# A change to a kernel

A Trainium2 kernel in raw Bass. Each change is traced through the code before it is run; then its result is given, and at the end why.

## The inputs

From the reference program:

~~~python
kernel_name = 'mk_gnn_preln_d4_gnn_r8_5c631a'
~~~

The reference program's inputs, by name, type and shape:

~~~text
x: float32 [12500, 64]
src: int32 [200000]
dst: int32 [200000]
edge_attr_64: float32 [200000, 64]
edge_weight: float32 [200000]
edge_weight_n2: float32 [200000]
L0_gnn_msg_W1: float32 [192, 64]
L0_gnn_msg_b1: float32 [64]
L0_gnn_msg_W2: float32 [64, 64]
L0_gnn_msg_b2: float32 [64]
L0_gnn_upd_W1: float32 [128, 64]
L0_gnn_upd_b1: float32 [64]
L0_gnn_upd_W2: float32 [64, 64]
L0_gnn_upd_b2: float32 [64]
L1_gnn_W: float32 [64, 64]
L1_gnn_b: float32 [64]
L1_gnn_deg_coeff: float32 [2]
L1_gnn_coeff_param: float32 [3]
L1_gnn_scale_param: float32 [1]
L2_gnn_W1_l: float32 [64, 64]
L2_gnn_b1_l: float32 [64]
L2_gnn_W1_r: float32 [64, 64]
L2_gnn_W2_l: float32 [64, 64]
L2_gnn_b2_l: float32 [64]
L2_gnn_W2_r: float32 [64, 64]
L3_gnn_attn_w: float32 [128, 1]
L3_gnn_lin_w: float32 [64, 128]
L3_gnn_lin_b: float32 [64]
~~~

## The kernel

This version passes the check below. Parts that the changes do not touch are left out, as marked.

~~~python
from contextlib import ExitStack
import concourse.bass as bass
from concourse import mybir
P = 128
D = 64
TPC = 8
CE = P * TPC
U = 8
LEAD = 4
HOTS = 4
KEPT = 2
KRING = 6
# ... lines 13 to 36 left out
        self.sem, self.before = sem, 0
    def at(self, g):
        return self.before + g + 1
def gnn_kernel(nc, a, out):
# ... lines 41 to 43 left out
    C = -(-E // CE)
# ... lines 45 to 56 left out
    with ExitStack() as ctx:
# ... lines 58 to 126 left out
        ps = ctx.enter_context(nc.psum_tensor("ps", [P, 8, 512], F32))
# ... lines 128 to 505 left out
                    after(pe, "hT", g)
                    if take == "msg":
                        after(pe, "pre", g, -2 if not isinstance(g, int) or g + 2 < NG else -(NG - 1 - g))
                        after(pe, "wh", g, 1)
                        done(paired_products(pe, hT[s], "att", D, FIRST), "own")
                        return
                    after(pe, {None: "dst_row", "sage2": "row"}.get(take, "kept"), g, 1)
                    n, m = {None: ("upd", D), "prop": ("r1", D), "sage1": ("r2", D), "sage2": ("own", SPAN)}[take]
                    done(paired_products(pe, hT[s], n, m, SECOND), "own")
                def p_src(pe, g, s, turn):
                    after(pe, "src_row", g, 1)
                    done(paired_products(pe, hT[s], "src", D, FIRST), "src")
                def p_dst(pe, g, s, turn):
                    after(pe, "kept", g)
                    done(paired_products(pe, hT[s], "dst", D, SECOND), "dst")
                rowsrc = pair("rowsrc", [P, GT, D]) if take is None else None
                src_of["rowsrc"] = rowsrc
                made = locals()
                def groups(eng, plan):
                    def iteration(i, k, hi):
                        for lag, f in plan:
                            s = k - lag
                            if s < hi and not (isinstance(i, int) and i * 2 + s < 0):
                                f(eng, i * 2 + s, s % 2, i + (s // 2 + 1))
                    for k in range(6):
                        iteration(k // 2, k % 2, 2)
                    with loop(eng, 3, NG // 2) as i:
                        for k in range(2):
                            iteration(i, k, 2)
                    for k in range(2, 2 + max(lag for lag, _ in plan)):
                        iteration(NG // 2 - 1, k, 2)
                block = scratch.enter_context(nc.Block())
                sync_plan = [(rows[k][4], store(k)) for k in range(len(rows))] + ([(1, beside)] if beside else [])
                @block.sync
                def _(sp):
                    if early:
                        early(sp, after)
                    if sync_plan:
                        groups(sp, sync_plan)
                    for k in range(len(rows)):
                        for s in range(2):
                            sp.wait_ge(out_sem[k][s], outs[k] + 16 * (NG // 2))
                @block.vector
                def _(dve):
                    groups(dve, [(lag, made["v_" + f]) for lag, f in plan["v"]])
                @block.scalar
                def _(act):
                    if plan["a"]:
                        groups(act, [(lag, made["a_" + f]) for lag, f in plan["a"]])
                @block.tensor
                def _(pe):
                    groups(pe, [(lag, made["p_" + f]) for lag, f in plan["p"]])
                if take in ("prop", "sage1", "sage2"):
                    @block.gpsimd
                    def _(pool):
                        for g in range(NG):
                            nodes = slice(g * (GT * P), (g + 1) * (GT * P))
                            if take != "prop":
                                after(pool, "sums", g)
                            done(pool.memset(acc[0:TOP, nodes], 0.0), "zeroed")
                            if take == "sage2":
                                done(pool.memset(acc[TOP:TOP + 1, nodes], NEG), "no_max")
            for k in range(len(rows)):
                outs[k] += 16 * (NG // 2)
            for n in used:
                steps[n].before += NG
        s_acc0 = sem("acc_zeroed")
        gathered = [sem(f"gathered{k}") for k in range(U)]
        stored = [sem(f"kept_stored{k}") for k in range(KRING)]
        s_const, n_const = sem("constant_columns"), [0]
        s_next = sem("next_bases")
        s_kept = sem("columns_kept")
        n_next = [0]
        def zero_records():
            half = REC0 + 3300
            with nc.Block() as block:
                @block.vector
                def _(dve):
                    dve.memset(acc[:, REC0:half], 0.0).then_inc(s_acc0, 1)
                @block.gpsimd
                def _(pool):
                    pool.memset(acc[:, half:REC1], 0.0).then_inc(s_acc0, 1)
                    pool.memset(acc[:, DST0:DST1], 0.0).then_inc(s_acc0, 1)
        node_ps = ps[:, 1, 0:C]
        def weights_ps(b):
            return ps[:, 1, 256 + 32 * b:256 + 32 * (b + 1)].rearrange("p (k j) -> p k j", j=TPC)
        def move_bases(dve, to_start):
            if to_start:
                dve.tensor_copy(base_bc[:], base0[:]).then_inc(s_next, 1)
            else:
                dve.tensor_scalar(base_bc[:], base_bc[:], float(P), float(N), ALU.add, ALU.min).then_inc(s_next, 1)
            dve.drain()
            dve.tensor_copy(base_i[:], base_bc[0:1, :]).then_inc(s_next, 1)
            dve.tensor_scalar(node_of[:], base_bc[:], iota_p1[:, 0:1], -1.0, ALU.add, ALU.add).then_inc(s_next, 1)
            dve.tensor_scalar(node_ps, base_bc[:], iota_p1[:, 0:1], -1.0, ALU.add, ALU.add).then_inc(s_next, 1)
            dve.drain()
        def edge_pass(name, stages, src_table, cols, bufs, programs, rows_user, oh_user="sums", win_user="pre",
                      last_stage="acc", win_table=None, wcols=0, wroom=0, edges=False, by_row=None, pe_turns=U, oht=F32, kept=0, paces=()):
            with ExitStack() as scope:
                S = {n: scope.enter_context(nc.semaphore(f"{name}_{n}")) for n in stages.split()}
                loaded = [scope.enter_context(nc.semaphore(f"{name}_loaded{k}")) for k in range(2)]
                row_in = [scope.enter_context(nc.semaphore(f"{name}_row{k}")) for k in range(2 if by_row is not None else 0)]
                kept_in = [scope.enter_context(nc.semaphore(f"{name}_kept{h}")) for h in range(U if kept else 0)]
                FETCHED = TPC - kept
                def buf(n, shape, dt=F32, k=2):
                    return [scope.enter_context(nc.sbuf_tensor(f"{name}_{n}{i}", shape, dt)) for i in range(k)]
                B = {"G": buf("G", [P, TPC, cols], k=U), "idx": buf("idx", [P, TPC], I32, k=U),
                     "OH": buf("OH", [P, TPC, P], k=HOTS), "drel": buf("drel", [P, TPC])}
                if win_table is not None:
                    B["win"], B["OHT"] = buf("win", [P, wcols + wroom]), buf("OHT", [P, TPC, P], oht)
                if edges:
                    B["edge"] = buf("edge", [P, TPC, D])
                if by_row is not None:
                    B["row"] = buf("row", [P, CE], I16)
                for n, shape, dt, k in bufs:
                    B[n] = buf(n, shape, dt, k)
                load_inc = 16 * ((win_table is not None) + edges)
                with nc.Block() as block:
                    @block.vector
                    def _(dve):
                        if "msg" in B:
                            for m in B["msg"]:
                                dve.memset(m[:, :, D:D + 1], 1.0).then_inc(s_const, 1)
                            n_const[0] += len(B["msg"])
                            dve.wait_ge(s_const, n_const[0])
                        dve.tensor_copy(ps[:, 0, 0:P], iota_f[:]).then_inc(s_const, 1)
                        n_const[0] += 1
                        dve.wait_ge(s_const, n_const[0])
                        move_bases(dve, True)
                rounds = nc.values_load(rounds_i[0:1, 0:1], min_val=1, max_val=NT)
                with nc.Fori(0, rounds) as r:
                    def at(c, back=0):
                        return c + (1 + U - back)
                    def chunks(eng, *stages, per=U):
                        def iteration(i, k, hi):
                            for lag, body in stages:
                                s = k - lag
                                if s < hi and not (isinstance(i, int) and i * per + s < 0):
                                    body((i * per) + s, s % per, i + (s // per + 1), isinstance(i, int) and i * per + s == C - 1)
                        unrolled = -(-max(lag for lag, _ in stages) // per) or 1
                        for k in range(unrolled * per):
                            iteration(k // per, k % per, per)
                        with loop(eng, unrolled, C // per) as i:
                            for k in range(per):
                                iteration(i, k, per)
                        for k in range(C % per + max(lag for lag, _ in stages)):
                            iteration(C // per, k, C % per)
                    def wait_gather(eng, h, turn):
                        if kept:
                            eng.wait_ge(kept_in[h], turn * 16)
                        eng.wait_ge(gathered[h], turn * (16 * FETCHED))
                    def wait_loads(eng, h, turn, per=U):
                        eng.wait_ge(loaded[h % 2], turn * (per // 2 * load_inc) + (h // 2 + 1 - per // 2) * load_inc)
                    def wait_row(eng, h, turn):
                        eng.wait_ge(row_in[h % 2], turn * (U // 2 * 16) + (h // 2 + 1 - U // 2) * 16)
                    K = dict(wait_row=wait_row, S=S, B=B, at=at, rows_user=rows_user, oh_user=oh_user, wait_gather=wait_gather, wait_loads=wait_loads, chunks=chunks)
                    def run(eng, key, per=U):
                        chunks(eng, *[(lag, lambda c, h, turn, last, f=f: f(K, eng, c, h, turn)) for lag, f in programs[key]], per=per)
                    def gather(eng, c, h, turn):
                        eng.wait_ge(S[rows_user], at(c, U))
                        eng.wait_ge(S["idx"], at(c))
                        hold(eng)
                        for j in range(FETCHED):
                            if j % 2 == 0 and paces[j // 2]:
                                user, back = paces[j // 2]
                                if not (isinstance(c, int) and at(c, back) <= 0):
                                    eng.wait_ge(S[user], at(c, back))
# ... lines 673 to 750 left out
        def row_one_hot(K, dve, c, h, turn, user, beside_gathers):
            S, B, at, b = K["S"], K["B"], K["at"], h % 2
            K["wait_row"](dve, h, turn)
            dve.wait_ge(S[user], at(c, 2))
            if beside_gathers:
                dve.tensor_tensor(B["OHT"][b][:].rearrange("p j n -> p (j n)"), B["row"][b][:], node_ps[:, bass.ds(c, 1)].broadcast_to([P, CE]), ALU.is_equal).then_inc(S["oht"], 1)
            else:
                dve.tensor_scalar(B["OHT"][b][:].rearrange("p j n -> p (j n)"), B["row"][b][:], node_of[:, bass.ds(c, 1)], None, ALU.is_equal).then_inc(S["oht"], 1)
# ... lines 759 to 771 left out
        def msg_dve_split(K, dve, c, h, turn):
# ... lines 773 to 775 left out
            row_one_hot(K, dve, c, h, turn, "pre", True)
# ... lines 777 to 1537 left out
                                pe.wait_ge(chunk_in[k], (i + 1) * (16 * TPC))
                            for part in range(3):
                                ins = pe.matmul(ps[0:D, 7, SB:SB + P], chunk_rows[k][:, j, part * D:(part + 1) * D], chunk_oh[k][:, j // 2, :, j % 2],
                                                start=(j == 0 and part == 0), stop=(j == TPC - 1 and part == 2))
                            if j == TPC - 1:
                                ins.then_inc(S["csum"], 1)
                        def act_take(act, i, s):
                            g, q, n, m = place(i, s)
                            act.wait_ge(S["gathered"], n + 1)
                            need(act, S["summed"], n - RING + 1)
                            act.activation(G[s % RING][:, 0:m, :], ps[:, s % RING, 0:m * 3 * D].rearrange("p (c n) -> p c n", c=m), ACT.Copy).then_inc(S["taken"], 1)
                        def pe_gather(pe, i, s):
                            g, q, n, m = place(i, s)
                            nb, ring, b, w = batch(i, s)
                            if q % BATCH == 0:
                                pe.wait_ge(S["ohT"], nb + 1)
                            need(pe, S["taken"], n - RING + 1)
                            for c in range(m):
                                at = (q % BATCH * 2 + c) * P
                                for half in range(2):
                                    ins = pe.matmul(ps[:, s % RING, c * 3 * D:(c + 1) * 3 * D], ohT[b][:, half, at:at + P], T[:, 2 * (2 * q + c) + half, 0:3 * D],
                                                    start=(half == 0), stop=(half == 1))
                            ins.then_inc(S["gathered"], 1)
                        def pe_sum(pe, i, s):
                            g, q, n, m = place(i, s)
                            pe.wait_ge(S["taken"], n + 1)
                            pe.wait_ge(S["ohd"], n + 1)
                            if q == 0:
                                need(pe, S["red"], g - 1)
                            for c in range(m):
                                for half in range(2):
                                    ins = pe.matmul(ps[:, 5 + s // STEPS, half * 3 * D:(half + 1) * 3 * D], ohd[s % RING][:, c, half * P:(half + 1) * P], G[s % RING][:, c, :],
                                                    start=(q == 0 and c == 0 and half == 0), stop=(q == STEPS - 1 and c == m - 1), skip_group_check=True)
                            ins.then_inc(S["summed"], 1)
                        def pe_turn(pe, i, s):
                            g, q, n, m = place(i, s)
                            if q != STEPS - 1:
                                return
                            pe.wait_ge(S["red"], g + 1)
                            need(pe, S["added"], g)
                            pe.wait_ge(S["cadd"], g + 1)
                            hold(pe)
                            for half in range(2):
                                ins = pe.transpose(ps[0:D, 7, half * P:(half + 1) * P], red[s // STEPS][:, half, :], ident[:])
                            ins.then_inc(S["turned"], 1)
                        with nc.Block() as block:
                            @block.sync
                            def _(sp):
                                with nc.allow_non_contiguous_dma("rows for every partition"):
                                    flow(sp, (0, sp_load))
                            @block.vector
                            def _(dve):
                                flow(dve, (0, dve_one_hots), (18, dve_chunk), (11, dve_reduce), (21, dve_add), (33, dve_chunk_add))
                                dve.drain()
                                next_slots(dve, 12)
                                move_bases(dve, False)
                            @block.scalar
                            def _(act):
                                flow(act, (0, act_take))
                            @block.gpsimd
                            def _(pool):
                                pool_chunks(pool)
                            @block.tensor
                            def _(pe):
                                flow(pe, (0, pe_gather), (2, pe_sum), (16, pe_turn), (23, pe_chunk))
                        with nc.Block() as block:
                            @block.gpsimd
                            def _(pool):
                                for q in chunk_in:
                                    pool.wait_ge(q, XG // 2 * (16 * TPC))
                                pool.inc_swdge_sem(chunk_in, [XG // 2 * (16 * TPC)] * 2, mode="sub")
                            @block.sync
                            def _(sp):
                                for s in [*S.values(), *rows_in, *cols_in, s_held]:
                                    sp.sem_clear(s)
                    build_slots(name + "_next", rebuild, 1, False)
        def soft_act_prep(K, act, c, h, turn):
            S, B, at, b = K["S"], K["B"], K["at"], h % 2
            act.wait_ge(S["oht"], at(c))
            act.wait_ge(S["top"], at(c, 2))
# ... lines 1618 to 1624 stand in the diff
            act.activation(B["ab"][b][:], B["ab"][b][:], ACT.Exp).then_inc(S["ratio"], 1)
        def soft_act_ex(K, act, c, h, turn):
            S, B, at, b = K["S"], K["B"], K["at"], h % 2
            act.wait_ge(S["e4"], at(c))
            act.activation(weights_ps(b)[:, 2], B["e"][b][:, 3], ACT.Exp).then_inc(S["ex"], 1)
        def soft_pe_spread(K, pe, c, h, turn):
            S, B, at, b = K["S"], K["B"], K["at"], h % 2
            pe.wait_ge(S["lo"], at(c))
            pe.wait_ge(S["oht"], at(c))
            pe.wait_ge(S["joined"], at(c, 1))
            for j in range(TPC):
                ins = pe.matmul(ps[:, 4, 6 * j:6 * j + 6], B["OHT"][b][:, j, :], B["parts"][b][:], start=True, stop=True)
            ins.then_inc(S["spread"], 1)
        def soft_pe_peaks(K, pe, c, h, turn):
            S, B, at, b = K["S"], K["B"], K["at"], h % 2
            pe.wait_ge(S["peak"], at(c))
            pe.wait_ge(S["top_row"], at(c, 1))
            pe.matmul(ps[0:TOP + 1, 5, b * P:(b + 1) * P], B["win"][b][:, 1:2].broadcast_to([P, TOP + 1]), ident[:], start=True, stop=True).then_inc(S["peaks"], 1)
        def soft_pe_scores(K, pe, c, h, turn):
            S, B, at, b = K["S"], K["B"], K["at"], h % 2
            K["wait_gather"](pe, h, turn)
            pe.wait_ge(S["top"], at(c, 1))
            for j in range(TPC):
                ins = pe.transpose(banks(2)[:, j, :], B["G"][h][:, j, D + 1:D + 2].broadcast_to([P, P]), ident[:])
            ins.then_inc(S["scores"], 1)
        def ratios(b):
            return ps[0:D + 1, 6 + b, P:3 * P]
        def soft_pe_ratio(K, pe, c, h, turn):
            S, B, at, b = K["S"], K["B"], K["at"], h % 2
            pe.wait_ge(S["ratio"], at(c))
            pe.wait_ge(S["acc"], at(c, 2))
            pe.matmul(ratios(b), ones65[:], B["ab"][b][:], start=True, stop=True).then_inc(S["rows"], 1)
        def soft_pe_sum(K, pe, c, h, turn):
            pe.wait_ge(K["S"]["msg"], K["at"](c))
            sum_by_node(K, pe, lambda j: K["B"]["msg"][h % 2][:, j, :], D + 1, c, h)
        def soft_dve_top(K, dve, c, h, turn):
            S, B, at, b = K["S"], K["B"], K["at"], h % 2
            q, win = B["q"][b], B["win"][b]
            dve.wait_ge(S["scores"], at(c))
            dve.wait_ge(S["pen"], at(c))
            hold(dve)
            dve.tensor_tensor_reduce(B["junk"][0][:], two_banks(2), B["pen"][b].rearrange("p j n -> p (j n)"), 1.0, NEG, ALU.add, ALU.max,
                                     q[:, 0:1]).then_inc(S["top"], 1)
            K["wait_loads"](dve, h, turn)
            dve.wait_ge(S["top"], at(c))
            dve.tensor_tensor(q[:, 1:2], q[:, 0:1], win[:, 0:1], ALU.add).then_inc(S["u"], 1)
            dve.wait_ge(S["u"], at(c))
            dve.scalar_tensor_tensor(win[:, 1:2], q[:, 1:2], 0.01, q[:, 1:2], ALU.mult, ALU.max).then_inc(S["peak"], 1)
            hi, mid, lo = (B["parts"][b][:, 2 * k:2 * k + 2] for k in range(3))
            dve.wait_ge(S["spread"], at(c, 2))
            dve.wait_ge(S["peak"], at(c))
            dve.tensor_copy(hi, win[:]).then_inc(S["hi"], 1)
            dve.wait_ge(S["hi"], at(c))
            dve.tensor_tensor(q[:, 2:4], win[:], hi, ALU.subtract).then_inc(S["rest"], 1)
            dve.wait_ge(S["rest"], at(c))
            dve.tensor_copy(mid, q[:, 2:4]).then_inc(S["mid"], 1)
            dve.wait_ge(S["mid"], at(c))
            dve.tensor_tensor(lo, q[:, 2:4], mid, ALU.subtract).then_inc(S["lo"], 1)
        def soft_dve_row(K, dve, c, h, turn):
            S, B, at, b = K["S"], K["B"], K["at"], h % 2
            first = dve.value_load(base_i[0:1, bass.ds(c, 1)], min_val=0, max_val=N)
            best, peaks = acc[TOP:TOP + 1, bass.ds(first, P)], ps[TOP:TOP + 1, 5, b * P:(b + 1) * P]
            dve.wait_ge(S["peaks"], at(c))
            dve.wait_ge(S["top_row"], at(c, 1))
            hold(dve)
            dve.tensor_tensor(B["apart"][b][:], best, peaks, ALU.subtract).then_inc(S["apart"], 1)
            dve.tensor_tensor(best, best, peaks, ALU.max).then_inc(S["top_row"], 1)
            dve.wait_ge(S["apart"], at(c))
            dve.wait_ge(S["rows"], at(c, 2))
            dve.tensor_scalar(B["ab"][b][0:1, 0:P], B["apart"][b][:], 0.0, None, ALU.min)
            dve.tensor_scalar(B["ab"][b][0:1, P:2 * P], B["apart"][b][:], -1.0, 0.0, ALU.mult, ALU.min).then_inc(S["less"], 1)
        def soft_dve_score(K, dve, c, h, turn):
            S, B, at, b = K["S"], K["B"], K["at"], h % 2
            e, G = B["e"][b], B["G"][h]
            sp2 = weights_ps(b)
            K["wait_gather"](dve, h, turn)
            dve.wait_ge(S["spread"], at(c))
            dve.tensor_reduce(sp2[:, 0:2], ps[:, 4, 0:6 * TPC].rearrange("p (j k m) -> p m j k", k=3, m=2), AX, ALU.add).then_inc(S["joined"], 1)
            dve.wait_ge(S["joined"], at(c))
            dve.tensor_tensor(e[:, 0], G[:, :, D + 1], sp2[:, 0], ALU.add).then_inc(S["e1"], 1)
# ... lines 1705 to 1920 left out
        edge_pass("soft", "drel oh idx oht pen scores top u peak hi rest mid lo joined peaks apart top_row less ratio rows spread e1 e2 e3 e4 ex msg scaled by part sums acc",
# ... lines 1922 to 1927 left out
                  rows_user="msg", win_user="peaks", win_table=soft_dst, wcols=1, wroom=1, by_row=0, oht=BF16, paces=(None, ("spread", U - 2), ("scores", U - 3), ("sums", U - 1)))
# ... lines 1929 to 1953 left out
~~~

## The check

Each version is built for the chip and then run in the instruction-level simulator with its race detector on. The run must end, and the outputs must be finite and agree with the reference within bounds. A version can fail by a data race, a semaphore race, a deadlock, NaN or inf, wrong values, a read of memory that it has not written, or a refusal by the build. The simulator fills memory that was never written with NaN and refuses most reads of bytes that still belong to an earlier tile.

## Change 1, to the kernel above

~~~diff
--- before.py
+++ after.py
@@ -1618,7 +1618,7 @@
             act.activation(B["pen"][b][:], B["OHT"][b][:], ACT.Identity, bias=small[:, 8:9], scale=BIG).then_inc(S["pen"], 1)
         def soft_dve_turned(K, dve, c, h, turn):
             dve.wait_ge(K["S"]["pen"], K["at"](c, 2))
-            row_one_hot(K, dve, c, h, turn, "spread", False)
+            row_one_hot(K, dve, c, h, turn, "spread", True)
         def soft_act_ratio(K, act, c, h, turn):
             S, B, at, b = K["S"], K["B"], K["at"], h % 2
             act.wait_ge(S["less"], at(c))
~~~

### Trace

1. The diff has one hunk, in `soft_dve_turned`: the last argument of `row_one_hot(K, dve, c, h, turn, "spread", ...)` goes from False to True. In the soft pass the one-hot build changes from `dve.tensor_scalar(... node_of[:, bass.ds(c, 1)], None, ALU.is_equal)` to `dve.tensor_tensor(... node_ps[:, bass.ds(c, 1)].broadcast_to([P, CE]), ALU.is_equal)`. The buffers are `B["OHT"][b]`, `B["row"][b]`, and PSUM bank 1 columns 0:C in place of SBUF `node_of`. The waits (`wait_row`, "spread", "pen") and the increment of "oht" are unchanged.

2. Is the operand legal? In0 is `B["row"][b]`, [128, 1024] I16 in SBUF. In1 is one fp32 PSUM column broadcast over 1024 elements, and the output is [128, 1024] BF16 in SBUF (`oht=BF16`). Only one tensor input comes from PSUM, and the Trainium skill's PSUM page allows VectorE at most one. The fp32 address is a multiple of 4. The output is not in PSUM, so the narrow-write rule does not apply. Shapes match, since CE = 128*8 = 1024 and `p j n -> p (j n)` gives 1024.

3. Who writes node_ps before the first read? The pass opens with `move_bases(dve, True)`. It writes `node_of` and `node_ps` with the same expression, `base_bc + iota_p1 - 1 - 1`, then runs `dve.drain()`. This happens in a Block ahead of the round loop. At c=0 column 0 is written, in a middle trip column c, and at the last c=C-1 column C-1. Later rounds call `move_bases(dve, False)`, whose printed use writes both tensors as well. Values are therefore equal, and neither a stale nor a NaN read follows.

4. Could something overwrite columns 0:C inside the soft pass? Printed PSUM users in the soft stages are banks(2) for scores, bank 4 columns 0:48 for spread, bank 5 for peaks, and 6+b for ratios. In bank 1, `weights_ps(b)` starts at column 256+32b, so it spans 256:288 and 288:320. The formula for C is printed but E is not; the layout keeps C at or below 256 if the byte ranges are disjoint. No byte overlap is visible.

5. Bytes are not the unit of a PSUM conflict. The PSUM page says two engines on the same bank and quadrant at once collide even at disjoint columns. The question is therefore which other engine touches bank 1 during soft. `soft_act_ex` does: `act.activation(weights_ps(b)[:, 2], B["e"][b][:, 3], ACT.Exp).then_inc(S["ex"], 1)`. This is ScalarE writing bank 1 on all 128 partitions. Before the change, `soft_dve_turned` touched no PSUM. Now it reads bank 1 on all 128 partitions, 1024 elements long.

6. What orders the two? `soft_act_ex` for c waits only on `act.wait_ge(S["e4"], at(c))`. The other direction needs VectorE to pass a wait on "ex", or one that covers it, before its next one-hot. The waits of `soft_dve_turned` for chunk c' are pen(c'-2), the row load and spread(c'-2); none is "ex". "pen" is a ScalarE increment, but it only shows that `soft_act_prep` for c'-2 finished. "spread" comes from TensorE after lo. With c'=10 the thresholds are pen and spread for chunk 8, and ex of chunk 6, 7 or 8 may still be open. Spread(8) even precedes e1(8), because score waits on spread.

7. Does VectorE queue order close it? It would if each "ex" wait stood between e4(c) and the following turned call with no bank-1 read in between. The lags of the soft programs (lines 1922 to 1927) and the wait on "ex" are left out, so this is not settled. The stages are software-pipelined by lag, and turned is work for a later chunk, free of the score chain. It can fall between the e4 of one chunk and the ex wait of that chunk, and no semaphore in its own body forbids this.

8. Is the kernel elsewhere ordered by bank? `soft_pe_peaks` alternates columns `b * P` in bank 5 yet waits for `top_row` at(c, 1). So adjacent columns there are serialised although the bytes differ, which fits a bank-level check. The old SBUF operand in soft also kept this instruction away from bank 1.

9. Deadlock: no wait or increment moved, and "oht" still rises once per chunk. The slower `tensor_tensor` changes time only. Semaphore counts stay intact.

10. Weighing: legality, values and counts close. The remaining place is bank 1, between the VectorE read of `node_ps` and the ScalarE write of `weights_ps(b)[:, 2]`, with no ordering wait in the printed lines. The hidden program order could still close it. The forecast is a PSUM bank conflict reported as a data race, with a real chance of a pass.

Verdict before the run: it fails with a data race (chance of passing: 36 in 100).

### Result

The version failed with a data race.

~~~text
PsumBankConflict: PSUM bank conflict (core 0): Activation WRITE(ps) and the earlier DVE READ(ps) both use PSUM bank 1, partitions 0-31, and nothing orders them: the earlier instruction is DVE instruction #13162 and engine Activation is only synchronized with DVE instructions through #13161.
Prior Instruction I-28110 : DVE TensorTensor wait:S[soft_spread]>=9 out=[dt.bfloat16@soft_OHT0_set:[[1024, 128], [1, 1024]]] in=[dt.int16@soft_row0_set:[[1024, 128], [1, 1024]], dt.float32@ps_set+514:[[4096, 128], [0, 1024]]] op=AluOpType.is_equal  update:S[soft_oht]++1
Current Instruction I-30059 : ACT Activation wait:S[soft_e4]>=9 out=[dt.float32@ps_set+784:[[4096, 128], [1, 8]]] in=[dt.float32@soft_e0_set+24:[[32, 128], [1, 8]], 0, 1, 0] func=ActivationFunctionType.Exp  update:S[soft_ex]++1
~~~

## Trying a fix

Steps 5 and 6 found this fault. The one-hot of chunk 2 (spread>=9) reads `ps_set+514` in bank 1 as DVE #13162; `soft_act_ex` of chunk 0 (e4>=9) writes `ps_set+784`, synchronized only through #13161. `soft_dve_turned` has to wait for "ex" two chunks back, which `at(c, 2)` counts as 9 here.

~~~diff
--- before.py
+++ after.py
@@ -1619,4 +1619,5 @@
         def soft_dve_turned(K, dve, c, h, turn):
             dve.wait_ge(K["S"]["pen"], K["at"](c, 2))
+            dve.wait_ge(K["S"]["ex"], K["at"](c, 2))
             row_one_hot(K, dve, c, h, turn, "spread", True)
         def soft_act_ratio(K, act, c, h, turn):
~~~

The read for chunk c now follows the bank 1 write of c-2. The message puts e4 of chunk 0 before the one-hot of chunk 2, and e4 of chunk 1 likely follows it, which orders the next write. No count changes. The main risk is a deadlock in a later trip, if a left-out ScalarE stage ahead of `soft_act_ex` needs VectorE work behind the new wait. The first trip shows none, so a pass is likelier. Chance of passing: 80 in 100.

The patched version passed the check.

The pass confirms that the added wait on "ex" orders the read after the earlier write, without deadlock in the run, and that the next write is ordered as well; the patched version was not run on a chip. The patch cures the fault and keeps the PSUM operand. It gives up the overlap of a one-hot with the exponentials of two chunks before. "has to wait" is too strong: separate banks would also serve, if one is free. That e4 of chunk 1 follows the one-hot was a guess at left-out lines. So was "The first trip shows none", since the order of the ScalarE stages is left out; only the run shows that no deadlock arises.

## Why change 1 failed

The deciding rule is in the message and on the Trainium skill's PSUM page: two engines are kept apart by bank and quadrant, even where their columns are disjoint. Before the change the SBUF operand `node_of` kept this read out of PSUM, so no wait on "ex" was needed here. A chip is exposed too: by that page, overlapping accesses raise `PSUM_COLLISION`, and the colliding read mostly gets wrong data (not run).

The trace in hindsight. The forecast was right, and steps 5 and 6 decided it.

Step 3 is false at "`base_bc + iota_p1 - 1 - 1`": the call adds `iota_p1` and then -1.0 once, giving base_bc + iota_p1 - 1. Both tensors still get the same values.

Step 6's "ex of chunk 6, 7 or 8 may still be open" is partly a guess, since the lags are left out. The run shows the two-chunk gap, and the wait in the patched version covers exactly that gap. Step 6's "it only shows that `soft_act_prep` for c'-2 finished" is too strong: ScalarE's queue is in order, so "pen" also covers the ScalarE work placed before it. The message shows that "ex" of chunk c'-2 is not covered for c' = 2. Step 7's open doubt, whether the hidden order puts an "ex" wait between, is settled: it does not.

To carry over. When an operand moves from SBUF to PSUM, list every other engine's access to that bank and quadrant, disjoint columns included, and find the wait that orders each against the new read.
